# A change to a kernel

A Trainium2 kernel in raw Bass. Each change is traced through the code before it is run; then its result is given, and at the end why.

## The inputs

From the reference program:

~~~python
kernel_name = 'mk_gnn_ffn_d2_gnn_r32_72ac20'
~~~

The reference program's inputs, by name, type and shape:

~~~text
x: float32 [3125, 256]
src: int32 [50000]
dst: int32 [50000]
edge_type_8: int32 [50000]
L0_gnn_basis: float32 [4, 256, 256]
L0_gnn_w_comp: float32 [8, 4]
L0_gnn_bias: float32 [256]
L0_ffn_router_w: float32 [8, 256]
L0_ffn_w1: float32 [8, 682, 256]
L0_ffn_w2: float32 [8, 256, 682]
L0_ffn_w3: float32 [8, 682, 256]
L1_gnn_W_root: float32 [256, 256]
L1_gnn_W_neigh: float32 [256, 256]
L1_gnn_b: float32 [256]
L1_ffn_router_w: float32 [8, 256]
L1_ffn_w1: float32 [8, 256, 256]
L1_ffn_b1: float32 [8, 256]
L1_ffn_w2: float32 [8, 256, 256]
L1_ffn_b2: float32 [8, 256]
~~~

## The kernel

This version passes the check below. Parts that the changes do not touch are left out, as marked.

~~~python
from contextlib import ExitStack
import concourse.bass as bass
from concourse import mybir
F32 = mybir.dt.float32
F16 = mybir.dt.float16
BF16 = mybir.dt.bfloat16
I32 = mybir.dt.int32
ALU = mybir.AluOpType
ACT = mybir.ActivationFunctionType
AX_X = mybir.AxisListType.X
P = 128
N, D = 3125, 256
T = -(-N // P)
NP = T * P
# ... lines 15 to 17 left out
KS = 416
X, TOPK = 8, 2
H0 = 682
HH = H0 // 2
# ... lines 22 to 24 left out
KM = 56
EPS = 1e-5
# ... lines 27 to 33 left out
HALF_BITS = 11
COUNT_1 = 1
PERM_FROM = 13
GB = 8
BPW = 4
TG = 5
XB = 4
A_ROW = T * P
A_TILE = P * A_ROW
A_SIZE = T * A_TILE
U = 4
CG = 100
CODED = 4 * CG
BITS = 12
# ... lines 48 to 53 stand in the diff
LINK_PARTS = (0, 320, C)
LATE = 23
ZERO = 800
assert C * P >= E and CP % PB == 0 and KS % (2 * GB) == 0 and GB % BPW == 0
assert KS >= (E + T * (P - 1)) // P and KM >= (N * TOPK + X * (P - 1)) // P and T % 2 and KM % 2 == 0
assert CODED + LAG <= KS and all(c % U == 0 for c in CODE_PARTS + LINK_PARTS) and LINK_PARTS[1] + LAG <= LATE * 2 * GB
assert T % TG == 0 and C % U == 0 and CG % U == 0 and CODED >= C and NP < 1 << BITS and A_SIZE + U * P < 1 << 24
assert T ** BPW < 1 << 24 and P * PACK + N * NREL < 1 << 24 and NP * NREL <= PACK
def program(nc, a, out):
    rel_table = nc.dram_tensor("rel_table", [NP * NREL, D], F32)
    hn_tables = [nc.dram_tensor(f"hn_table{i}", [NP, D], F32) for i in range(2)]
    sorted_edges = nc.dram_tensor("sorted_edges", [P * KS, 1], I32)
    links = nc.dram_tensor("links", [A_SIZE + U * P, 1], F32)
    results = nc.dram_tensor("results", [CM * P, D], F32)
    with ExitStack() as ctx:
        def sb(name, shape, dt=F32):
            return ctx.enter_context(nc.sbuf_tensor(name, shape, dt))
# ... lines 71 to 73 left out
        hn = sb("hn", [P, T, D])
        consts = sb("consts", [P, 3 * P])
        ident, below, lane = (consts[:, i * P:(i + 1) * P] for i in range(3))
# ... lines 77 to 102 left out
        bucket = sort_work[:, 0:2 * C].rearrange("p (l c) -> p l c", l=2)
        msort = sort_work[:, :].rearrange("p (i e c) -> p i e c", i=2, e=X)
        place = sb("place", [P, C], I32)
        load = sb("load", [P, C], I32)
        perm_pos = sb("perm_pos", [P, 2 * CP])
        row_of, col_of = perm_pos[:, 0:CP], perm_pos[:, CP:2 * CP]
        link_i = perm_pos[:, 0:C].bitcast(I32)
        part_a, part_b = gidx[:, 0:CP].bitcast(F32), gloc[:, 0:CP]
        block_of = sb("block_of", [1, KS // BPW], I32)
        expert_words = sb("expert_words", [1, KM // XB], I32)
        slot_expert = sb("slot_expert", [1, KM + 2])
        stats = sb("stats", [P, T, 6])
        mean = sb("mean", [P, T])
        rstd = sb("rstd", [P, T])
# ... lines 117 to 123 stand in the diff
        rank = sb("rank", [P, CM])
        place_i = sb("place_i", [P, 2, CM], I32)
        place_h = sb("place_h", [P, 2, CM], F16)
        tok_rows = sb("tok_rows", [P, KM + XB + 2, 2], I32)
        slot_tok = sb("slot_tok", [P, 3, KM])
        deg = sb("deg", [P, 2, T])
        ARENA = 4 * X * H0 + (NHC - 1) * X * D
        arena = sb("arena", [P, ARENA])
        def at(off, *shape, dt=F32, parts=P):
            n = 1
            for d in shape:
                n *= d
            n = n // 2 if dt in (F16, BF16) else n
# ... lines 137 to 173 left out
        acc0 = hn[:, :, :]
        hnf = hn[:, :, :].rearrange("p a b -> p (a b)")
# ... lines 176 to 201 left out
        ps = ctx.enter_context(nc.psum_tensor("ps", [P, 8, 512], F32))
# ... lines 203 to 215 left out
        stat_out, scaled, centered, acc_in = map(sem, "stat_out scaled centered acc_in".split())
        var_out, std_out, normed, turned, turned_in, routed = map(
            sem, "var_out std_out normed turned turned_in routed".split())
# ... lines 219 to 233 left out
        hn_stored = [sem(f"hn_stored{i}") for i in range(2)]
# ... lines 235 to 238 left out
        back = [sem(f"back{g}") for g in range(CM // TG)]
        combined, root_mm, root_out, pre_out, h_out = map(
            sem, "combined root_mm root_out pre_out h_out".split())
        gg_out, tanh_out, tanh_added, out_stored = map(
            sem, "gg_out tanh_out tanh_added out_stored".split())
        passed = {e: sem(f"passed_{e}") for e in ("sp", "pool", "act", "dve", "pe")}
        def hold(e, eng, semaphore, value):
            if isinstance(value, int):
                if value > 0:
                    eng.wait_ge(semaphore, value)
            else:
                eng.wait_ge(semaphore, value)
                eng.sem_inc(passed[e], 1)
        def result_order():
            return [choice * T + t for t in range(0, T, TG) for choice in range(TOPK)]
# ... lines 254 to 259 stand in the diff
            with eng.Fori(1, T // 2) as i:
                body(i * 2 + 1, 1)
                body(i * 2 + 2, 0)
        def rounds(eng, n, body, first=0):
            if first == 0:
                body(0)
            with eng.Fori(max(first, 1), n) as i:
                body(i)
        block = ctx.enter_context(nc.Block())
        @block.sync
        def _(sp):
            full = (T - 1) * P
            for i, name in enumerate(("src", "dst", "et")):
                sp.dma_start(raw[:, i, :], a[name]).then_inc(edges_in, 16)
# ... lines 274 to 303 left out
            for t in range(PERM_FROM, T):
                if t == T - 2:
                    sp.wait_ge(turned, T)
# ... lines 307 to 332 left out
            def store_table(table, rows, ready, past, stored):
                for t in range(0, T, TG):
                    sp.wait_ge(ready, past + t + TG)
                    sp.dma_start(table[t * P:(t + TG) * P, :].rearrange("(t p) d -> p t d", p=P),
                                 rows[:, t:t + TG, :]).then_inc(stored, 16)
            def load_results(l):
                for j in range(2):
                    sp.wait_ge(ys_stored[j], 16 * (KM // 2) * (l + 1))
                for c in result_order():
                    whole = TG - 1 if (c + TG) % T == 0 else TG
                    sp.dma_start(y_back[:, c:c + whole, :], results[c * P:(c + whole) * P, :].rearrange("(t p) d -> p t d", p=P)
                                 ).then_inc(back[c // TG], 16)
                    if whole < TG:
                        at_ = (c + whole) * P
                        sp.dma_start(y_back[0:N - full, c + whole, :], results[at_:at_ + N - full, :]
                                     ).then_inc(back[c // TG], 16)
            store_table(hn_tables[0], hn, normed, T, hn_stored[0])
            for k in range(NHC):
                n = min(HC, H0 - k * HC)
                if k == W2_EARLY:
                    sp.wait_ge(tok_permuted, 1)
                if k == NHC - 1:
                    sp.wait_ge(tokens_placed, 1)
                    sp.wait_ge(hn_stored[0], 16 * T // TG)
                if k == 0:
                    sp.wait_ge(links_zeroed, 16 * (T + 1))
                sp.dma_start(w2[k][0:n, :].rearrange("p (e d) -> p e d", e=X),
                             a["w2"][:, k * HC:k * HC + n, :].rearrange("e h d -> h e d")).then_inc(w2_in, 16)
            load_results(0)
            for i, name in enumerate(("W_root", "W_neigh")):
# ... lines 363 to 381 stand in the diff
                end = min(t + TG, T - 1)
                sp.dma_start(out[t * P:end * P, :].rearrange("(t p) d -> p t d", p=P), x[:, t:end, :]
                             ).then_inc(out_stored, 16)
            sp.dma_start(out[full:N, :], x[0:N - full, T - 1, :]).then_inc(out_stored, 16)
            sp.wait_ge(out_stored, 16 * (T // TG + 1))
        @block.gpsimd
        def _(pool):
            pool.memset(x[:, T - 1, :], 0.0).then_inc(zero_set, 1)
            pool.memset(ones[:, :], 1.0).then_inc(set_pool, 1)
            pool.memset(packed, 0).then_inc(pad_set, 1)
            def scatter_edges():
                for k in range(C_SCAT):
                    pool.indirect_dma_start(
                        sorted_edges[:, :], bass.IndirectOffsetOnAxis(ap=place[:, k:k + 1], axis=0),
# ... lines 396 to 402 left out
                        gath[k % (2 * GB)], None, rel_table[:, :],
                        bass.IndirectOffsetOnAxis(ap=gidx[:, k:k + 1], axis=0),
                    ).then_inc(gathered[k % (2 * GB)], 16)
            def add_links(batch):
                if batch * U in LINK_PARTS:
                    pool.wait_ge(links_known, LINK_PARTS.index(batch * U) + 1)
                if batch:
                    pool.wait_ge(links_added, 16 * U * batch)
                for k in range(batch * U, (batch + 1) * U):
                    pool.indirect_dma_start(
                        links[:, :], bass.IndirectOffsetOnAxis(ap=link_i[:, k:k + 1], axis=0),
                        shared[:, k:k + 1], None, compute_op=ALU.add,
                    ).then_inc(links_added, 16)
# ... lines 416 to 422 stand in the diff
                                            ).then_inc(xs_in[k % XB], 16)
                def results_out(k):
                    pool.wait_ge(y_out, k + (g + 1))
                    pool.indirect_dma_start(
                        results[:, :], bass.IndirectOffsetOnAxis(ap=tok_rows[:, k + XB + 2, 1:2], axis=0),
                        ys[:, k % 2, :], None, bounds_check=CM * P - 1, oob_is_err=False
                    ).then_inc(ys_stored[k % 2], 16)
                batch = ADDS_EARLY
                for k in range(XB):
                    tokens_in(k)
                for k in range(KM):
                    if k + XB < KM:
                        pool.wait_ge(xs_turned, k + (g + 1))
                        tokens_in(k + XB)
                    if l == 0:
                        for _ in range(2 if k % 3 == 2 else 1):
# ... lines 439 to 460 left out
        def _(act):
            def std(n):
                act.wait_ge(var_out, n)
                act.activation(rstd[:, :], rstd[:, :], ACT.Sqrt).then_inc(std_out, 1)
            def turn(n, used, per=1, base=0):
                def body(t, j):
                    hold("act", act, turned, t + (n * T + 1))
                    if not isinstance(t, int) or t >= 2:
                        hold("act", act, used, (t - 1) * per + base)
                    act.copy(hT[:, j, :, :].rearrange("p k d -> p (k d)"), ps[:, 6 + j, 0:D]).then_inc(turned_in, 1)
                return body
            def normalise():
                act.wait_ge(scaled, 1)
                for t in range(T + 1):
                    if t < T:
                        act.activation(hn[:, t, :], x[:, t, :], ACT.Identity, bias=mean[:, t:t + 1]).then_inc(centered, 1)
                    if t:
                        act.wait_ge(centered, t)
                        act.activation(hn[:, t - 1, :], hn[:, t - 1, :], ACT.Copy, scale=rstd[:, t - 1:t]
                                       ).then_inc(normed, 1)
            def z_copy(t):
# ... lines 482 to 484 left out
                act.copy(zT[:, t % 2, :], ps[:, 6 + t % 2, D:D + P]).then_inc(z_in, 1)
            def hT_copy(t):
                act.wait_ge(turned, t + 1)
                if t >= 2:
                    act.wait_ge(z_mm, t - 1)
                act.copy(hT[:, t % 2, :, :].rearrange("p k d -> p (k d)"), ps[:, 6 + t % 2, 0:D]).then_inc(turned_in, 1)
            def relations():
# ... lines 492 to 494 left out
                for t in range(T):
# ... lines 496 to 501 left out
                    for g in range(4):
# ... lines 503 to 505 left out
                        act.copy(rel_out[:, t % 2, g * 512:(g + 1) * 512], ps[:, g, :]).then_inc(rel_copied, 1)
            def scale_rows(first, end):
                for i in range(first, end):
# ... lines 509 to 511 left out
                    for b in range(PB):
                        c, at_ = i * PB + b, i % PR * PB + b
                        last = act.activation(perm_b[:, at_, :], perm_hot[:, at_, :], ACT.Copy, scale=part_b[:, c:c + 1])
                    last.then_inc(perm_scaled, 1)
            def edge_codes(n):
                cs = slice(CODE_PARTS[n] * P, CODE_PARTS[n + 1] * P)
# ... lines 518 to 531 left out
            def experts(l):
                g = l * KM
                def xsT_copy(k, j):
                    hold("act", act, xs_turned, k + (g + 1))
                    hold("act", act, h_mm, k + (g - 1))
                    act.copy(xsT[:, j, :, :].rearrange("p k d -> p (k d)"), ps[:, 5, 0:D]).then_inc(xsT_in, 1)
                def slot(k, j, last=False):
# ... lines 539 to 546 left out
                    if not last:
# ... lines 548 to 552 left out
                def hidT_copy(k, j):
                    hold("act", act, hid_turned, k + (g + 1))
                    hold("act", act, y_mm, k + (g - 1))
                    if l == 0:
                        act.copy(hidT[0:HC, j, 0:4, :], ps[0:HC, 6, :].rearrange("p (k d) -> p k d", k=4)
                                 ).then_inc(hidT_act, 1)
                    else:
                        act.copy(hidT[:, j, 0:2, :], ps[:, 6 + j, 0:D].rearrange("p (k d) -> p k d", k=2)
# ... lines 561 to 568 left out
                slot(KM - 1, 1, last=True)
                if l == 1:
                    hidT_copy(KM - 1, 1)
            def second(n, t, i):
                act.wait_ge(rest_out, n * T + t + 1)
                act.copy(parts[:, i, 1, t, 0:D], rest[:, t % 2, :]).then_inc(second_part, 1)
            def root_parts():
                for t in range(T):
                    turn(2, root_mm)(t, t % 2)
# ... lines 578 to 584 left out
            def neigh_part(t):
                act.wait_ge(root_mm, t + 1)
                act.copy(parts[:, 0, 0, t, 0:D], ps[:, t % 4, D:2 * D]).then_inc(first_part, 1)
            def turn_links(n):
                act.wait_ge(links_in[n % 2], 16 * (n // 2 + 1))
                if n >= 2:
                    act.wait_ge(dense_mm, n - 1)
                act.copy(links_h[:, n % 2, :], links_f[:, n % 2, :]).then_inc(links_turned, 1)
            def h_parts():
                turn_links(0)
                for t in range(T):
                    turn_links(t + 1)
                    act.wait_ge(h_out, t + 1)
                    act.copy(parts[:, 1, 0, t, 0:D], hn[:, t, :]).then_inc(first_part, 1)
                    second(1, t, 1)
            def square_parts():
                act.wait_ge(dense_mm, T)
                for t in range(T):
                    act.activation(parts[:, 0, 0, t, 0:D], hn[:, t, :], ACT.Square).then_inc(first_part, 1)
# ... lines 604 to 616 stand in the diff
            count_same()
            std(2)
            pairs(act, turn(1, routed))
            softmax_exp(1)
            experts(0)
            std(3)
            root_parts()
# ... lines 624 to 631 stand in the diff
        def _(pe):
            pe.wait_ge(consts_in, 144)
            pe.wait_ge(set_pool, 1)
            def count(n, buckets):
                pe.wait_ge(ranked, n)
                pe.matmul(ps[:, 4, 416:416 + buckets], below, cnt[:, 0, 0:buckets], start=True, stop=True)
                pe.matmul(ps[:, 4, 464:464 + buckets], ones[:, :], cnt[:, 0, 0:buckets], start=True, stop=True
                          ).then_inc(counted, 1)
            def turned_tiles(n, source, use, first=0, end=T, norm=None):
                def turn(t):
                    if t >= 2:
                        pe.wait_ge(turned_in, n * T + t - 1)
                    if norm is not None:
                        pe.wait_ge(normed, norm * T + t + 1)
                    for k in range(2):
                        last = pe.transpose(ps[:, 6 + t % 2, k * P:(k + 1) * P], source(t, k), ident)
                    last.then_inc(turned, 1)
                turn(first)
                for t in range(first, end):
                    if t + 1 < end:
                        turn(t + 1)
                    pe.wait_ge(turned_in, n * T + t + 1)
                    use(t, t % 2)
            def hn_half(t, k):
                return hn[:, t, k * P:(k + 1) * P]
            def relations():
                def turn(t):
                    if t >= 2:
                        pe.wait_ge(z_in, t - 1)
                    pe.wait_ge(normed, t + 1)
                    for k in range(2):
                        last = pe.transpose(ps[:, 6 + t % 2, k * P:(k + 1) * P], hn_half(t, k), ident)
                    last.then_inc(turned, 1)
                def compose(t):
                    pe.wait_ge(turned_in, t + 1)
                    for k in range(2):
                        last = pe.matmul(ps[:, 6 + t % 2, D:D + P], comp[:, k, :], hT[:, t % 2, k, :],
                                         start=(k == 0), stop=(k == 1))
                    last.then_inc(z_mm, 1)
                turn(0)
                turn(1)
# ... lines 673 to 675 left out
                for t in range(T):
# ... lines 677 to 679 left out
                    if t + 2 < T:
                        turn(t + 2)
# ... lines 682 to 691 left out
            def permute(first, end):
                for i in range(first, end):
                    pe.wait_ge(perm_scaled, i + 1)
                    pe.wait_ge(perm_out, i + 1)
                    for b in range(PB):
                        n, at_ = i * PB + b, i % PR * PB + b
                        for part, rows in enumerate((perm_a, perm_b)):
                            last = pe.matmul(ps[:, 4 + part, 0:KS], rows[:, at_, :], perm_col[:, at_, :],
                                             start=(n == 0), stop=(n == CP - 1))
                        last.then_inc(permuted, 1)
            def router_tile(l):
                def use(t, j):
                    for k in range(2):
                        last = pe.matmul(ps[:, 4, t * X:(t + 1) * X], hT[:, j, k, :], rw[:, l, k, :],
                                         start=(k == 0), stop=(k == 1))
                    last.then_inc(routed, 1)
                return use
            def root_tile(t, j):
                if t >= 4:
                    pe.wait_ge(root_out, t - 3)
                for k in range(2):
                    last = pe.matmul(ps[:, t % 4, :], hT[:, j, k, :], w_layer1[:, k, :], start=(k == 0), stop=(k == 1))
                last.then_inc(root_mm, 1)
# ... lines 715 to 720 left out
                    if b % 2 == 0 and k >= 8:
                        pe.wait_ge(added, k - 6)
                    pe.matmul(sums_at(b), hot[:, b, :], gath[b], start=True, stop=True).then_inc(summed, 1)
                    if LAG <= k < LAG + CODED:
                        same_edges(k - LAG)
            def same_edges(k):
                if k in CODE_PARTS:
                    pe.wait_ge(codes_out, CODE_PARTS.index(k) + 1 if k < CG else 4)
                if k >= 3:
                    pe.wait_ge(same_in, k - 2)
                group, c, u = slice(k // CG * 32, k // CG * 32 + 32), k % CG, k % U
                to = ps[:, 4 + k % 3, :]
                pe.matmul(to, codes[group, c * P:(c + 1) * P], codes[group, (c - u) * P:(c - u + U) * P],
# ... lines 734 to 739 stand in the diff
                pe.wait_ge(links_turned, n + 1)
                if n >= 2:
                    pe.wait_ge(pre_out, n - 1)
# ... lines 743 to 748 stand in the diff
                        lhsT = links_h[:, n % 2, c * P:(c + 1) * P]
                        if n < T:
                            w = D + 1 if part == 0 else D
                            last = pe.matmul(ps[:, n % 2, 0:w], lhsT, parts[:, 0, part, c, 0:w], start=start, stop=stop)
                        else:
                            last = pe.matmul(ps[:, n % 2, :], lhsT, parts[:, :, part, c, 0:D], start=start, stop=stop)
                last.then_inc(dense_mm, 1)
            def place_tokens(l):
                for c in range(CM):
                    if c % HG == 0:
                        pe.wait_ge(hots_out, (l * CM + c) // HG + 1)
                    last = pe.matmul(ps[:, 5, 0:2 * KM], hot_rows[l][:, c, :], hot_cols[l][:, c, :],
                                     start=(c == 0), stop=(c == CM - 1))
                last.then_inc(tok_permuted, 1)
            def experts(l):
                g = l * KM
                def xs_turn(k, j):
                    hold("pe", pe, xs_in[j], (k - j + XB + g) * (16 // XB))
                    hold("pe", pe, xsT_in, k + g)
                    for c in range(2):
                        last = pe.transpose(ps[:, 5, c * P:(c + 1) * P], xs[:, j, c * P:(c + 1) * P], ident)
                    last.then_inc(xs_turned, 1)
                def hidden(k, j, e):
                    hold("pe", pe, xsT_in, k + (g + 1))
                    if l == 0:
                        hold("pe", pe, hid_out, k)
                        for w in range(2):
                            for b in range(2):
                                for c in range(2):
                                    last = pe.matmul(ps[:, 2 * w + b, 0:HH], xsT[:, j, c, :],
                                                     w13[:, 2 * w + c, bass.ds(e * H0 + b * HH, HH)],
                                                     start=(c == 0), stop=(c == 1))
                    else:
# ... lines 782 to 784 left out
                        last = pe.matmul(ps[:, j, 0:D], ones[0:1, :], e1b[0:1, 0, bass.ds(e * D, D)],
                                         start=False, stop=True)
                    last.then_inc(h_mm, 1)
                def results(k, j, e):
# ... lines 789 to 794 left out
                    if l == 0:
                        for c in range(NHC):
                            n = min(HC, H0 - c * HC)
                            last = pe.matmul(ps[:, 4, 0:D], hidT[0:n, j, c, :], w2[c][0:n, bass.ds(e * D, D)],
                                             start=(c == 0), stop=(c == NHC - 1))
                    else:
                        for c in range(2):
                            last = pe.matmul(ps[:, 4, 0:D], hidT[:, j, c, :], e1w2[:, c, bass.ds(e * D, D)],
                                             start=(c == 0), stop=(c == 1))
                    last.then_inc(y_mm, 1)
                def hidden_turn(k, j):
                    hold("pe", pe, hid_out, k + (g + 1))
                    if l == 0:
                        for c in range(NHC):
                            n = min(HC, H0 - c * HC)
                            last = pe.transpose(ps[0:n, 6 + c // 4, (c % 4) * P:(c % 4 + 1) * P],
                                                hid[:, c * HC:c * HC + n], ident)
                    else:
                        for c in range(2):
                            last = pe.transpose(ps[:, 6 + j, c * P:(c + 1) * P],
                                                hid[:, j * D + c * P:j * D + (c + 1) * P], ident)
                    last.then_inc(hid_turned, 1)
                def slots(k0, group=None, last=False):
# ... lines 818 to 821 left out
                    for j in range(XB):
                        k = k0 + j
                        more = j < XB - 1 or not last
# ... lines 825 to 838 left out
                    if last:
# ... lines 840 to 850 left out
                with pe.Fori(1, KM // XB - 1) as i:
                    slots(i * XB, i)
                slots(KM - XB, last=True)
            relations()
            pe.wait_ge(list_ready, 1)
            edge_sums()
            turned_tiles(1, hn_half, router_tile(0), norm=1)
            count(2, X)
            place_tokens(0)
            experts(0)
            pe.wait_ge(wl_in, 48)
            turned_tiles(2, hn_half, root_tile, norm=2)
            pe.wait_ge(root_out, T)
# ... lines 864 to 870 stand in the diff
        @block.vector
        def _(dve):
            steps = [0]
            def then(ins):
                steps[0] += 1
                ins.then_inc(dve_step, 1)
                dve.wait_ge(dve_step, steps[0])
            def also(ins):
                steps[0] += 1
                ins.then_inc(dve_step, 1)
            def over_p(row, n):
                return row.unsqueeze(2).to_broadcast([row.shape[0], row.shape[1], n])
            def over_n(row, n):
                return row.unsqueeze(1).to_broadcast([row.shape[0], n, row.shape[1]])
            def rank_items(buckets, b, c, hots, scans, hots_flat, scans_flat, result):
# ... lines 886 to 890 left out
                dve.tensor_tensor(cnt[:, 0, 0:b], upto[:, 1:b + 1], upto[:, 0:b], ALU.subtract).then_inc(ranked, 1)
# ... lines 892 to 897 left out
                then(dve.tensor_tensor(cnt[:, 3, 0:b], cnt[:, 2, 0:b], cnt[:, 1, 0:b], ALU.subtract))
                then(dve.tensor_tensor(cnt[:, 3, 0:b], cnt[:, 3, 0:b], ps[:, 4, 416:416 + b], ALU.add))
                then(dve.scalar_tensor_tensor(cnt[:, 3, 0:b], cnt[:, 3, 0:b], -1.0, upto[:, 0:b], ALU.add, ALU.subtract))
# ... lines 901 to 947 left out
            def sort_edges():
# ... lines 949 to 956 left out
                rest_of = slice(C_SCAT, C)
# ... lines 958 to 964 left out
            def permute():
                for i in range(CP // PB):
                    if i >= PR:
                        dve.wait_ge(permuted, (i - PR + 1) * PB)
                    cs, ring = slice(i * PB, (i + 1) * PB), slice(i % PR * PB, (i % PR + 1) * PB)
# ... lines 970 to 984 left out
            def place_links(n):
                cs = slice(*LINK_PARTS[n:n + 2])
# ... lines 987 to 1004 left out
            def layer_norm(n):
                n_ = TG
                with dve.Fori(0, T // n_) as i:
                    for u in range(n_):
                        t = i * n_ + u
                        dve.bn_stats(stats[:, bass.ds(t, 1), :].rearrange("p a b -> p (a b)"),
                                     x[:, bass.ds(t, 1), :].rearrange("p a b -> p (a b)")).then_inc(stat_out, 1)
                dve.wait_ge(stat_out, n * T)
                then(dve.tensor_tensor(mean[:, :], stats[:, :, 1], stats[:, :, 4], ALU.add))
                then(dve.tensor_tensor(rstd[:, :], stats[:, :, 1], stats[:, :, 4], ALU.subtract))
                then(dve.tensor_tensor(rstd[:, :], rstd[:, :], rstd[:, :], ALU.mult))
                then(dve.tensor_scalar(rstd[:, :], rstd[:, :], 0.25, EPS, ALU.mult, ALU.add))
                then(dve.tensor_tensor(stats[:, :, 2], stats[:, :, 2], stats[:, :, 5], ALU.add))
                then(dve.scalar_tensor_tensor(rstd[:, :], stats[:, :, 2], 1.0 / D, rstd[:, :], ALU.mult, ALU.add))
                dve.tensor_scalar(mean[:, :], mean[:, :], 0.5, None, ALU.mult).then_inc(var_out, 1)
                dve.wait_ge(std_out, n)
                then(dve.reciprocal(rstd[:, :], rstd[:, :]))
                if n == 1:
                    then(dve.tensor_scalar(mean[:, :], mean[:, :], -1.0, None, ALU.mult))
                    dve.sem_inc(scaled, 1)
                    return
                with dve.Fori(0, T // n_) as i:
                    for u in range(n_):
                        t = bass.ds(i * n_ + u, 1)
                        dve.tensor_scalar(hn[:, t, :], x[:, t, :], mean[:, t], rstd[:, t],
                                          ALU.subtract, ALU.mult).then_inc(normed, 1)
# ... lines 1031 to 1079 left out
            def rest_of_first(n, t, source):
# ... lines 1081 to 1084 left out
                dve.tensor_tensor(rest[:, t % 2, :], source, parts[:, i, 0, t, 0:D], ALU.subtract).then_inc(rest_out, 1)
            def third(n, t):
                dve.wait_ge(second_part, n * T + t + 1)
                i = 1 if n == 1 else 0
                dve.tensor_tensor(parts[:, i, 2, t, 0:D], rest[:, t % 2, :], parts[:, i, 1, t, 0:D], ALU.subtract
                                  ).then_inc(third_part, 1)
            def root_parts():
                dve.wait_ge(wl_in, 48)
                for t in range(T):
                    rest_of_first(0, t, ps[:, t % 4, D:2 * D])
                    dve.tensor_tensor(hn[:, t, :], ps[:, t % 4, 0:D], bias1, ALU.add).then_inc(root_out, 1)
# ... lines 1096 to 1098 left out
            def h_tiles():
                for t in range(T):
# ... lines 1101 to 1104 left out
                    then(dve.reciprocal(deg[:, 1, t:t + 1], deg[:, 1, t:t + 1]))
                    dve.scalar_tensor_tensor(hn[:, t, :], sums[:, 0:D], deg[:, 1, t:t + 1], hn[:, t, :],
                                             ALU.mult, ALU.add).then_inc(pre_out, 1)
                    dve.wait_ge(pre_out, t + 1)
                    dve.tensor_scalar(hn[:, t, :], hn[:, t, :], 0.0, None, ALU.max).then_inc(h_out, 1)
                    rest_of_first(1, t, hn[:, t, :])
                    third(1, t)
            def square_tiles():
                for t in range(T):
                    then(dve.tensor_tensor(square[:, t % 2, :], hn[:, t, :], hn[:, t, :], ALU.mult))
                    rest_of_first(2, t, square[:, t % 2, :])
                    if t:
                        third(2, t - 1)
                third(2, T - 1)
            def diff_tiles():
                for t in range(T):
                    sums, h = ps[:, (T + t) % 2, :], hn[:, t, :]
                    gg, hh = rest[:, t % 2, :], square[:, t % 2, :]
                    also(dve.scalar_tensor_tensor(hh, h, deg[:, 0, t:t + 1], h, ALU.mult, ALU.mult))
                    dve.wait_ge(dense_mm, T + t + 1)
                    then(dve.scalar_tensor_tensor(gg, sums[:, D:2 * D], -2.0, h, ALU.mult, ALU.mult))
                    dve.tensor_tensor(gg, gg, sums[:, 0:D], ALU.add).then_inc(pre_out, 1)
                    dve.wait_ge(pre_out, T + t + 1)
# ... lines 1128 to 1134 stand in the diff
                then(dve.tensor_copy(flat[0].rearrange("p a b -> p (a b)"), ps[:, 4, 0:T * X]))
                then(dve.tensor_reduce(tops[:, 0, :], flat[0], AX_X, ALU.max))
                dve.tensor_tensor(flat[1], flat[0], over_p(tops[:, 0, :], X), ALU.subtract).then_inc(lgm_out, 1)
                dve.wait_ge(exp_out, l + 1)
                then(dve.tensor_reduce(tops[:, 0, :], flat[1], AX_X, ALU.add))
                then(dve.reciprocal(tops[:, 0, :], tops[:, 0, :]))
                then(dve.tensor_tensor(flat[1], flat[1], over_p(tops[:, 0, :], X), ALU.mult))
                for c in range(TOPK):
                    then(dve.tensor_reduce(gates[:, c, :], flat[1], AX_X, ALU.max))
                    then(dve.tensor_tensor(flat[2], flat[1], over_p(gates[:, c, :], X), ALU.is_equal))
                    then(dve.scalar_tensor_tensor(flat[2], flat[2], -float(X), over_n(iota_x8, T), ALU.mult, ALU.add))
                    then(dve.tensor_reduce(choice[:, c, :], flat[2], AX_X, ALU.min))
                    if c + 1 < TOPK:
                        then(dve.tensor_tensor(flat[2], over_n(iota_x, T), over_p(choice[:, c, :], X), ALU.is_equal))
# ... lines 1149 to 1154 left out
                then(dve.reciprocal(tops[:, 1, :], tops[:, 1, :]))
# ... lines 1156 to 1163 left out
                then(dve.tensor_scalar(place_i[:, 1, :], place_i[:, 0, :], 7, None, ALU.logical_shift_right))
                then(dve.tensor_scalar(place_i[:, 0, :], place_i[:, 0, :], P - 1, None, ALU.bitwise_and))
                then(dve.tensor_copy(place_h[:, 0, :], place_i[:, 0, :]))
                then(dve.tensor_tensor(place_h[:, 1, :], place_i[:, 1, :], ch, ALU.add))
                if l == 0:
                    dve.wait_ge(links_zeroed, 16 * (T + 1))
                for c in range(0, CM, HG):
                    cs = slice(c, c + HG)
                    cols = hot_cols[l][:, cs, :].rearrange("p c (i k) -> p i c k", i=2)
                    also(dve.tensor_tensor(hot_rows[l][:, cs, :], over_n(rows_h, HG), over_p(place_h[:, 0, cs], P),
                                           ALU.is_equal))
                    then(dve.tensor_tensor(cols[:, 0], over_n(slots_h, HG), over_p(place_h[:, 1, cs], KM), ALU.is_equal))
                    also(dve.tensor_tensor(cols[:, 1], cols[:, 0], over_p(choice_ids[:, 1, cs], KM), ALU.mult))
# ... lines 1177 to 1185 stand in the diff
                ids, empty, back_to = (slot_tok[:, i, :] for i in range(3))
                then(dve.tensor_scalar(empty, ps[:, 5, KM:2 * KM], 0.0, SKIP, ALU.is_equal, ALU.mult))
                then(dve.tensor_copy(ids, ps[:, 5, KM:2 * KM]))
                then(dve.scalar_tensor_tensor(ids, ps[:, 5, 0:KM], float(P), ids, ALU.mult, ALU.add))
                also(dve.scalar_tensor_tensor(tok_rows[:, XB + 2:, 1], ids, -1.0, empty, ALU.add, ALU.add))
                then(dve.tensor_scalar(back_to, ids, NP + 1.0, float(NP), ALU.is_ge, ALU.mult))
                then(dve.scalar_tensor_tensor(back_to, ids, -1.0, back_to, ALU.add, ALU.subtract))
                then(dve.tensor_scalar(tok_rows[:, 0:KM, 0], back_to, 0.0, None, ALU.max))
                dve.sem_inc(tokens_placed, 1)
                pack_experts()
            def biased_results():
                dve.wait_ge(e1_in, 96)
                dve.wait_ge(experts_known, 2)
# ... lines 1199 to 1231 left out
            def combine(l):
                done = l * CM
                for c0 in result_order():
                    parts = 2 if (c0 + TG) % T == 0 else 1
                    dve.wait_ge(back[c0 // TG], 16 * parts * (l + 1))
                    if c0 >= T:
                        dve.wait_ge(combined, done)
                    for c in range(c0, c0 + TG):
# ... lines 1240 to 1251 left out
            layer_norm(1)
# ... lines 1253 to 1256 left out
            then(dve.tensor_copy(lane_ps, lane))
            unpack()
            dve.memset(zeros, 0.0).then_inc(zeros_set, 1)
            edge_sums()
            then(dve.scalar_tensor_tensor(x[:, :, :], acc0, 0.0, x[:, :, :], ALU.max, ALU.add))
            layer_norm(2)
            place_links(1)
            route(0)
            gated_hidden()
            combine(0)
            layer_norm(3)
            then(dve.memset(parts[:, 0, 0, :, D], 1.0))
            root_parts()
# ... lines 1270 to 1276 stand in the diff
def kernel(**inputs):
    import numpy as np
    import concourse.bacc as bacc
    from concourse.bass_utils import run_bass_kernel_spmd as run
    def c(name):
        return np.ascontiguousarray(inputs[name])
    def edges(name, fill):
        v = np.full(P * C, fill, np.int32)
        v[:E] = inputs[name]
        return v.reshape(P, C)
    def by_column(name):
        v = np.full((CODED, P), NP, np.int32)
        v[:C] = edges(name, NP).T
        return v.reshape(4, CG * P)
# ... lines 1291 to 1331 left out
~~~

## The check

Each version is built for the chip and then run in the instruction-level simulator with its race detector on. The run must end, and the outputs must be finite and agree with the reference within bounds. A version can fail by a data race, a semaphore race, a deadlock, NaN or inf, wrong values, a read of memory that it has not written, or a refusal by the build. The simulator fills memory that was never written with NaN and refuses most reads of bytes that still belong to an earlier tile. The race detector takes semaphore waits and drains, with what follows from them, as order. Queue order serves between TensorE's matmuls and transposes, except in the row-tile case below; on another engine it does not order a compute instruction's write after an earlier compute instruction's read, whatever the distance. It also counts as data races, when nothing orders them, two engines on one PSUM bank and 32-partition quadrant, reads included; two matmuls from different row tiles of one tiling mode into one bank and quadrant; and two Pool instructions in which different Q7 cores both read or both write the same 16 partitions, the cores being counted from each operand's start partition. A wait on an engine's compute instruction covers its earlier compute instructions. Most reads of SBUF or PSUM bytes last written under another tensor's name are refused, padding included.

## Change 1, to the kernel above

~~~diff
--- before.py
+++ after.py
@@ -48,6 +48,7 @@
 ONE = 2047
 EQUAL = 32 * 32 * 32
 NPART = 3
+NORM_ENDS = (5, 10, 15, 20, 24, T)
 ADDS_EARLY = 9
 LAG = 2 * GB
 CODE_PARTS = (0, 28, 52, 76, 100)
@@ -117,7 +118,7 @@
         upto = sb("upto", [P, T + 1])
         cnt = sb("cnt", [P, 4, T])
         cnt_i = sb("cnt_i", [P, T], I32)
-        hT = sb("hT", [P, 2, 2, P])
+        hT = sb("hT", [P, 4, 2, P])
         gates = sb("gates", [P, TOPK, T])
         tops = sb("tops", [P, 2, T])
         choice = sb("choice", [P, TOPK, T])
@@ -254,6 +255,15 @@
         def perm_span(t, g):
             q, n, groups = (t - PERM_FROM) * 4 + g, CP // PB, (T - PERM_FROM) * 4
             return q * n // groups, (q + 1) * n // groups
+        def router_units(t):
+            if t < T - 4:
+                return [(t - 6, 3, 10)] if t >= 6 else []
+            if t < T - 1:
+                u = 2 * t - 27
+                return [(u + j, 3 + 10 * j, 10 + 10 * j) for j in range(2) if u + j < NORM_ENDS[3]]
+            return [(NORM_ENDS[3] + j, 16 + j, 21 + j) for j in range(4)]
+        def turned_at(u):
+            return ps[:, 6 + u % 2, u // 2 % 2 * D:(u // 2 % 2 + 1) * D]
         def pairs(eng, body):
             for t in range(3):
                 body(t, t % 2)
@@ -363,19 +373,27 @@
                 sp.dma_start(w_layer1[:, :, i * D:(i + 1) * D], a[name].rearrange("(k p) d -> p k d", p=P)).then_inc(wl_in, 16)
             sp.dma_start(bias1, a["bias1"].to_broadcast([P, D])).then_inc(wl_in, 16)
             sp.wait_ge(links_added, 16 * C)
+            def store_group(g):
+                t0, t1 = (0, *NORM_ENDS)[g:g + 2]
+                sp.wait_ge(normed, 3 * T + t1)
+                sp.dma_start(hn_tables[1][t0 * P:t1 * P, :].rearrange("(t p) d -> p t d", p=P), hn[:, t0:t1, :]
+                             ).then_inc(hn_stored[1], 16)
             for n in range(2 * T):
                 if n >= 2:
                     sp.wait_ge(links_turned, n - 1)
                 t = n % T
+                if n > T and t - 4 in NORM_ENDS:
+                    store_group(NORM_ENDS.index(t - 4))
                 sp.dma_start(links_f[:, n % 2, :], links[t * A_TILE:(t + 1) * A_TILE, :].rearrange("(p c) o -> p (c o)", p=P)
                              ).then_inc(links_in[n % 2], 16)
+            store_group(NORM_ENDS.index(24))
             sp.wait_ge(dense_mm, 2 * T)
             for k in range(2):
                 for name, w in (("e1w1", e1w1), ("e1w2", e1w2)):
                     sp.dma_start(w[:, k, :].rearrange("p (e h) -> p e h", e=X),
                                  a[name][:, k * P:(k + 1) * P, :].rearrange("e c h -> c e h")).then_inc(e1_in, 16)
                 sp.dma_start(e1b[:, k, :], a[f"e1b{k + 1}"].to_broadcast([P, X * D])).then_inc(e1_in, 16)
-            store_table(hn_tables[1], hn, normed, 3 * T, hn_stored[1])
+            store_group(len(NORM_ENDS) - 1)
             load_results(1)
             for t in range(0, T, TG):
                 sp.wait_ge(combined, CM + (t + TG) * TOPK)
@@ -416,7 +434,7 @@
             def slots(l):
                 g = l * KM
                 pool.wait_ge(tokens_placed, l + 1)
-                pool.wait_ge(hn_stored[l], 16 * T // TG)
+                pool.wait_ge(hn_stored[l], 16 * (len(NORM_ENDS) if l else T // TG))
                 def tokens_in(k):
                     pool.indirect_dma_start(xs[:, k % XB, :], None, hn_tables[l][:, :],
                                             bass.IndirectOffsetOnAxis(ap=tok_rows[:, k, 0:1], axis=0)
@@ -604,13 +622,28 @@
                     if t:
                         second(2, t - 1, 0)
                 second(2, T - 1, 0)
+            def std_group(g):
+                ts = slice(*(0, *NORM_ENDS)[g:g + 2])
+                act.wait_ge(var_out, 4 + g)
+                act.activation(rstd[:, ts], rstd[:, ts], ACT.Sqrt).then_inc(std_out, 1)
+            def turn_unit(u):
+                act.wait_ge(turned, 3 * T + u + 1)
+                if u >= 4:
+                    act.wait_ge(routed, T + u - 3)
+                act.copy(hT[:, u % 4, :, :].rearrange("p k d -> p (k d)"), turned_at(u)).then_inc(turned_in, 1)
             def tanh_parts():
                 for t in range(T):
+                    if t in NORM_ENDS:
+                        std_group(NORM_ENDS.index(t))
                     if t + 1 < T:
                         turn_links(T + t + 1)
+                    for u, _, _ in router_units(t):
+                        turn_unit(u)
                     act.wait_ge(gg_out, t + 1)
                     act.activation(rest[:, t % 2, :], rest[:, t % 2, :], ACT.Tanh, scale=deg[:, 1, t:t + 1]
                                    ).then_inc(tanh_out, 1)
+                std_group(len(NORM_ENDS) - 1)
+                turn_unit(T - 1)
             std(1)
             normalise()
             relations()
@@ -624,8 +657,6 @@
             h_parts()
             square_parts()
             tanh_parts()
-            std(4)
-            pairs(act, turn(3, routed, base=T))
             softmax_exp(2)
             experts(1)
         @block.tensor
@@ -734,6 +765,16 @@
                           start=True, stop=False)
                 pe.matmul(to, ident_h, before_h[:, (U - 1 - u) * P:(2 * U - 1 - u) * P], start=False, stop=True
                           ).then_inc(same_mm, 1)
+            def turn_unit(u):
+                pe.wait_ge(normed, 3 * T + u + 1)
+                if u >= 4:
+                    pe.wait_ge(turned_in, 3 * T + u - 3)
+                for k in range(2):
+                    last = pe.transpose(turned_at(u)[:, k * P:(k + 1) * P], hn_half(u, k), ident)
+                last.then_inc(turned, 1)
+            def route_unit(u):
+                pe.wait_ge(turned_in, 3 * T + u + 1)
+                router_tile(1)(u, u % 4)
             def dense(n):
                 if n == T:
                     pe.wait_ge(third_part, 2 * T)
@@ -743,6 +784,11 @@
                 for c in range(T):
                     if n >= T:
                         pe.wait_ge(third_part, 2 * T + c + 1)
+                        for u, turn_c, use_c in router_units(n - T):
+                            if c == turn_c:
+                                turn_unit(u)
+                            if c == use_c:
+                                route_unit(u)
                     order = range(NPART) if n >= T or c < T - 1 else (1, 2, 0)
                     for i, part in enumerate(order):
                         start, stop = c == 0 and i == 0, c == T - 1 and i == NPART - 1
@@ -864,7 +910,8 @@
             pe.wait_ge(third_part, T)
             for n in range(2 * T):
                 dense(n)
-            turned_tiles(3, hn_half, router_tile(1), norm=3)
+            turn_unit(T - 1)
+            route_unit(T - 1)
             count(3, X)
             place_tokens(1)
             experts(1)
@@ -1128,7 +1175,29 @@
                     dve.tensor_tensor(gg, gg, hh, ALU.add).then_inc(gg_out, 1)
                     dve.wait_ge(tanh_out, t + 1)
                     dve.tensor_tensor(x[:, t, :], x[:, t, :], gg, ALU.add).then_inc(tanh_added, 1)
-                dve.wait_ge(tanh_added, T)
+                    if t + 1 in NORM_ENDS:
+                        last_norm(NORM_ENDS.index(t + 1))
+            def last_norm(g):
+                ts = slice(*(0, *NORM_ENDS)[g:g + 2])
+                dve.wait_ge(tanh_added, ts.stop)
+                for t in range(ts.start, ts.stop):
+                    dve.bn_stats(stats[:, t, :], x[:, t, :]).then_inc(stat_out, 1)
+                dve.wait_ge(stat_out, 3 * T + ts.stop)
+                m, r, st = mean[:, ts], rstd[:, ts], stats[:, ts, :]
+                then(dve.tensor_tensor(m, st[:, :, 1], st[:, :, 4], ALU.add))
+                then(dve.tensor_tensor(r, st[:, :, 1], st[:, :, 4], ALU.subtract))
+                then(dve.tensor_tensor(r, r, r, ALU.mult))
+                then(dve.tensor_scalar(r, r, 0.25, EPS, ALU.mult, ALU.add))
+                then(dve.tensor_tensor(st[:, :, 2], st[:, :, 2], st[:, :, 5], ALU.add))
+                then(dve.scalar_tensor_tensor(r, st[:, :, 2], 1.0 / D, r, ALU.mult, ALU.add))
+                dve.tensor_scalar(m, m, 0.5, None, ALU.mult).then_inc(var_out, 1)
+                dve.wait_ge(std_out, 4 + g)
+                then(dve.reciprocal(r, r))
+                for t in range(ts.start, ts.stop):
+                    dve.tensor_scalar(hn[:, t, :], x[:, t, :], mean[:, t:t + 1], rstd[:, t:t + 1],
+                                      ALU.subtract, ALU.mult).then_inc(normed, 1)
+                dve.wait_ge(normed, 3 * T + ts.stop)
+                then(dve.tensor_tensor(x[:, ts, :], x[:, ts, :], hn[:, ts, :], ALU.add))
             def route(l):
                 flat = [lg[:, i, :, :] for i in range(4)]
                 dve.wait_ge(routed, (l + 1) * T)
@@ -1177,9 +1246,6 @@
                     dve.wait_ge(dve_step, steps[0])
                     dve.tensor_tensor(cols[:, 0], cols[:, 0], over_p(choice_ids[:, 0, cs], KM), ALU.mult
                                       ).then_inc(hots_out, 1)
-                if l == 1:
-                    dve.wait_ge(normed, 4 * T)
-                    then(dve.tensor_tensor(x[:, :, :], x[:, :, :], hn[:, :, :], ALU.add))
                 cm2 = msort[0:1, :, :, :].rearrange("p j a b -> p (j a b)")[:, 0:KM * X]
                 slot_experts(X, KM, cm2, slot_expert[:, 2:])
                 dve.wait_ge(tok_permuted, l + 1)
@@ -1270,7 +1336,6 @@
             h_tiles()
             square_tiles()
             diff_tiles()
-            layer_norm(4)
             route(1)
             biased_results()
             combine(1)
~~~

### Trace

Step 1. Hunks in order; T = ceil(3125/128) = 25.
- `NORM_ENDS = (5, 10, 15, 20, 24, T)`: six groups for the last norm.
- `hT` grows from 2 to 4 slots (2 KiB more per partition).
- `router_units(t)` schedules units inside the second dense pass. `turned_at(u)` maps unit u to bank `6 + u % 2`, half `u // 2 % 2`.
- SP: `store_group` replaces the last `store_table`. It waits on `normed` and increments `hn_stored[1]`.
- Pool: the wait on `hn_stored[1]` becomes 16 * 6.
- ACT: `std_group` and `turn_unit` go into `tanh_parts`; `std(4)` and `pairs(...turn(3...))` are removed.
- PE: `turn_unit` and `route_unit` go into `dense`; the old `turned_tiles(3, ...)` becomes unit 24 only.
- DVE: `last_norm(g)` goes into `diff_tiles`; `layer_norm(4)` and the x + hn add in `route` are removed.

Step 2. Schedule of `router_units` by hand.
- t = 0..5 give nothing.
- t = 6..20 give units 0..14, turned at c=3 and used at c=10.
- t = 21 has u = 15: (15,3,10), (16,13,20). t = 22 gives 17 and 18. t = 23 gives 19 only, because 20 < 20 is false.
- t = 24 gives (20,16,21), (21,17,22), (22,18,23), (23,19,24).
- Unit 24 follows the loop. All 25 units appear once, in the same order on PE and ACT, so the counts `3 * T + u + 1` are consistent.

Step 3. Do the norm counts match? Three earlier norms give `var_out` 3, `std_out` 3, `stat_out` 75 and `normed` 75. Group g waits for `std_out` 4 + g, and ACT waits for `var_out` 4 + g; the last is g = 5, value 9. `stat_out` is awaited at `3 * T + ts.stop`, 80 first and 100 last. `tanh_added` is awaited at 5, 10, ..., 25. These agree, and the removed `dve.wait_ge(tanh_added, T)` is covered by group 5.

Step 4. Can the new waits close a cycle? First group: DVE finishes tile 4, enters `last_norm(0)`, and needs `std_out` 4. ACT gives it at the top of t = 5, after the tanh of tile 4 that DVE already consumed. PE in dense(31) (t = 6) waits at c=3 for `normed` 76, which follows. Middle: unit 10 at t = 16 needs group 2, which ends after tile 14. That needs dense_mm 40, already given by dense(39).

Last: at t = 24, unit 20 needs `normed` 96, from group 4 after tile 23, which needs dense(48). ACT runs `std_group(4)` at the top of t = 24, before its copies of units 20 to 23. Unit 24 needs group 5, after dense(49) and tile 24; ACT runs `std_group(5)` before `turn_unit(24)`. No cycle appears.

Step 5. Can SP stall the link loads? `store_group` runs at t = 9, 14, 19, 24 for groups 0 to 3. At t = 24 it waits for `normed` 95, given after tile 19. ACT wants the link block of n = 49 only at its t = 23. No stall. Group 4 is stored after the loop and group 5 after the expert loads: six DMAs, 96, which matches Pool's wait.

Step 6. Are hn and x overwritten while still read? `last_norm` writes hn only for tiles whose `diff_tiles` step is done. ACT's earlier read, `ACT.Square` of hn, lies behind `second_part`, which DVE has waited on in `third`. x += hn follows `dve.wait_ge(normed, 3 * T + ts.stop)`, and no later diff tile touches that x. SP and PE only read hn afterwards. This is ordered.

Step 7. Is an hT slot rewritten under a matmul? ACT writes slot `u % 4` after `act.wait_ge(routed, T + u - 3)`, so unit u-4 has been used. For u < 2 the earlier readers are the root matmuls, and slots 2 and 3 are new. PE increments `turned` for unit u after them, and matmuls complete in program order. Slots are safe.

Step 8. Are the PSUM halves safe? Four slots lie in two banks: units u and u-2 share bank `6 + u % 2` in different halves. PE waits only `pe.wait_ge(turned_in, 3 * T + u - 3)`, which covers the copy of unit u-4. Does anything order the copy of unit u-2 before the transpose of u?

For t = 6..23, `route_unit` of each unit precedes the next `turn_unit`, and its `pe.wait_ge(turned_in, 3 * T + u + 1)` covers that unit's own copy. For example, turn 15 at c=3, route 15 at c=10, turn 16 at c=13. Those trips are ordered.

Step 9. At t = 24 the turns come before the uses. PE at c=16 transposes unit 20 into bank 6, columns 0:256 (20 // 2 % 2 = 0), and `turned` reaches 96. ACT may then run `act.copy(..., turned_at(20))`, reading bank 6. At c=17 PE turns unit 21 into bank 7 after `turned_in` 93. At c=18 PE turns unit 22 into bank 6, columns 256:512, after `turned_in` >= 75 + 22 - 3 = 94, meaning unit 18 copied. The copy of unit 20 brings `turned_in` to 96, and PE first waits for that in `route_unit(20)` at c=21.

Step 10. Could another wait give that order? PE's other waits between c=16 and c=18 are `third_part`, at `2 * T + c + 1`, and `normed`, at 96 to 98. `normed` for units 20 to 23 comes from group 4. DVE takes `std_out` from ACT's `std_group(4)`, which ACT issues before `turn_unit(20)`, so it carries nothing about the copy. `third_part` comes from `square_tiles`, long before. Dense matmuls between the turns add time but no order.

So a TensorE write and a ScalarE read on bank 6, all four quadrants, are unordered. The same holds at c=19: unit 23 into bank 7 waits for `turned_in` 95, while unit 21's copy makes it 97. The Trainium skill's PSUM page says that two engines on one bank and quadrant collide even at disjoint columns, and that guarding must go by bank. The different halves therefore do not help.

Step 11. Remaining places. Bank 4 receives router tiles at `t * X` while dense uses banks 0 and 1; DVE reads bank 4 only after `routed` 2T. After the loop, unit 24 goes into bank 6 after `route_unit(23)`, so the copies through 23 are done. Operand forms (fp32 transpose into PSUM, column slices of mean and rstd as scalars) match those already used. The SBUF total cannot be formed from the printed lines; growth is small.

Step 12. Weighing: counts, progress, hn, x and hT hold. The one fault is the four-slot reuse distance laid over two banks, exposed only at t = 24 by units 22 and 23. Values would probably come out right, since the halves are disjoint and matmuls fill the gap, but no semaphore gives the order on any schedule. The forecast is a PSUM bank race between PE's transpose of unit 22 and ACT's copy of unit 20.

Verdict before the run: it fails with a data race (chance of passing: 7 in 100).

### Result

The version failed with a data race.

~~~text
PsumBankConflict: PSUM bank conflict (core 0): Activation READ(ps) and the earlier PE WRITE(ps) both use PSUM bank 6, partitions 0-31, and nothing orders them: the earlier instruction is PE instruction #7245 and engine Activation is only synchronized with PE instructions through #7235.
Prior Instruction I-17023 :  PE Matmult out=[dt.float32@ps_set+3456:[[4096, 128], [1, 128]]] in=[dt.float32@consts_set:[[384, 128], [1, 128]], dt.float32@hn_set+5760:[[6400, 128], [1, 128]]] start_tensor_calc=True stop_tensor_calc=True is_transpose=True tile_size=(128, 128) tile_position=(0, 0)  update:S[turned]++1
Current Instruction I-7007 : ACT TensorCopy wait:S[routed]>=42 out=[dt.float32@hT_set:[[1024, 128], [1, 256]]] in=[dt.float32@ps_set+3072:[[4096, 128], [1, 256]]]  update:S[turned_in]++1
~~~

## Trying a fix

Steps 8 to 10 found this fault. The PE write at 3456 is unit 22's second transpose, bank 6 column 384; the ACT read at 3072, with `routed` >= 42, is unit 20's copy. Each transpose must wait for the copy two units earlier, its bank's previous user.

~~~diff
--- before.py
+++ after.py
@@ -768,6 +768,6 @@
             def turn_unit(u):
                 pe.wait_ge(normed, 3 * T + u + 1)
-                if u >= 4:
-                    pe.wait_ge(turned_in, 3 * T + u - 3)
+                if u >= 2:
+                    pe.wait_ge(turned_in, 3 * T + u - 1)
                 for k in range(2):
                     last = pe.transpose(turned_at(u)[:, k * P:(k + 1) * P], hn_half(u, k), ident)
~~~

Unit 22 now waits for `turned_in` 96, unit 23 for 97, so the copies of units 20 and 21 precede them. Those copies need only turns already issued and `routed` 42 and 43, reached before t = 24, so no cycle forms. No space or increment changes. A later fault in the routing or second expert pass, hidden so far, is the main risk, but its order looks kept. Chance of passing: 88 in 100.

The patched version passed the check.

The run confirms the forecast: the check passes, in the simulator only, since the patched version was not run on a chip. The patch cures the fault for units 22 and 23 with two changed lines, and for the other units the wait was already implied. It gives up transposing unit 22 before the copy of unit 20 is done, and unit 23 before the copy of unit 21 is done. The four `hT` slots stay.

## Why change 1 failed

The deciding rule is the one step 10 takes from the PSUM page: order goes by bank and quadrant, not by columns. Before the change, `turned_tiles` reused a bank only after `turned_in` reached `n * T + t - 1`, the copy of tile t-2, and that protected these banks. Where the two overlap in time, a chip would raise `PSUM_COLLISION`, and the copy could read wrong data (not run).

The trace in hindsight. Steps 8 to 10 decided it, and step 9 named the very pair in the message. The patched version settles in the simulator that the schedule makes progress and that the group norms give right values, since only the reuse wait differs. Step 10's second pair, unit 23's transpose against unit 21's copy in bank 7, is the same fault and is closed by the same wait. Step 11 left the SBUF total open because printed lines do not form it. Step 12's guess that the values would come out right stays untested for the failing version, which stopped at the race; its ground that the halves are disjoint does not hold for a chip, by the rule of step 10.

To carry over. When a PSUM ring between two engines is deepened by splitting banks into column ranges, check on every trip that the reuse is ordered at the distance at which a bank and quadrant come back, not a slot. A trip that issues several turns before the first use can lose an order that other waits gave elsewhere.
